# A change to a kernel

A Trainium2 kernel in raw Bass for eight cores. Each change is traced through the code before it is run; then its result is given, and at the end why.

## The inputs

From the reference program:

~~~python
kernel_name = 'mk_hybrid_d2_jaxref_r8_7bf472'
~~~

The reference program's inputs, by name, type and shape, before any split over the cores:

~~~text
L0_attn_a_hidden_states: float32 [4, 512, 256]
L0_attn_a_in_proj_w: float32 [512, 256]
L0_attn_a_gate_proj_w: float32 [512, 256]
L0_attn_a_out_proj_w: float32 [256, 512]
L0_attn_a_conv_weight: float32 [512, 4]
L0_attn_a_conv_bias: float32 [512]
L0_attn_a_dt_w: float32 [8, 64]
L0_attn_a_dt_b: float32 [8]
L0_attn_a_A_log: float32 [8, 64]
L0_attn_a_B: float32 [8, 64]
L0_attn_a_C: float32 [8, 64]
L0_attn_a_D: float32 [8, 64]
L0_attn_b_Wq: float32 [256, 256]
L0_attn_b_Wk: float32 [64, 256]
L0_attn_b_Wv: float32 [64, 256]
L0_attn_b_memory: float32 [64, 64]
L0_attn_b_memory_norm: float32 [64, 1]
L0_attn_b_memory_weight: float32 [1]
L0_ffn_SU_ug: float32 [256]
L0_ffn_SU_dp: float32 [1024]
L0_ffn_Wscale_ug: float32 [2048]
L0_ffn_Wscale_dp: float32 [256]
L0_ffn_W_up: float32 [1024, 256]
L0_ffn_W_gate: float32 [1024, 256]
L0_ffn_W_down: float32 [256, 1024]
L1_attn_a_W_c: float32 [256, 64]
L1_attn_a_b_c: float32 [64]
L1_attn_a_W_d: float32 [64, 768]
L1_attn_a_b_d: float32 [768]
L1_attn_a_W_o: float32 [256, 256]
L1_attn_a_b_o: float32 [256]
L1_attn_b_w_attn: float32 [256, 288]
L1_attn_b_w_out: float32 [256, 256]
L1_ffn_ln1_w: float32 [256]
L1_ffn_ln2_w: float32 [256]
L1_ffn_Wq: float32 [256, 256]
L1_ffn_Wk: float32 [256, 256]
L1_ffn_Wv: float32 [256, 256]
L1_ffn_Wo: float32 [256, 256]
L1_ffn_A: float32 [256, 16]
L1_ffn_B: float32 [16, 1024]
L1_ffn_W_in_base: float32 [1024, 256]
L1_ffn_W_up_base: float32 [1024, 256]
L1_ffn_W_down: float32 [256, 1024]
~~~

## The kernel

This version passes the check below. Parts that the changes do not touch are left out, as marked.

~~~python
from contextlib import ExitStack
import concourse.bass as bass
from concourse import mybir
P = 128
F32 = mybir.dt.float32
BF16 = mybir.dt.bfloat16
ALU = mybir.AluOpType
ACT = mybir.ActivationFunctionType
AX = mybir.AxisListType
CORES = 8
SEQS, T, D = 4, 512, 256
SHARERS = CORES // SEQS
TT = T // P
HALVES = 2
H = T // HALVES
HT = H // P
# ... lines 17 to 25 left out
HEADS = 16
QUADS = HEADS // 4
VW = 17
# ... lines 29 to 39 left out
LAST = len(MIXED) - 1
ATTENTION = ("local", "latent", "modulated", "shared")
ATTENDING = [l for l, kind in enumerate(MIXED) if kind in ATTENTION]
# ... lines 43 to 49 left out
    def at(self, key):
        return self.sem, self.values.get(key, 1)
# ... lines 52 to 56 left out
    def wait_free(self, pe):
        if self.last:
            pe.wait_ge((self.act if self.last == "act" else self.dve).sem, self.fills[self.last])
# ... lines 60 to 65 left out
def kind_of(l):
    return MIXED[l]
def hidden_stages(l, s):
    return [("hid", l, s, j) for j in range(FP)] + [("down", l, s), ("added", l, s)]
def front(l, s):
    kind = MIXED[l]
    parts = [(l, s, "k"), (l, s, "q")]
    stages = [("c", l, s)] if kind == "latent" else []
    if l == LAST:
        parts = [(l, s, "k")] + [(l, 0, "q")] * (s == HALVES - 1)
        stages = [("nT_own",)] * (s == HALVES - 1)
    for name in ("projection", "rest", "second", "parted"):
        stages += [(name, *p) for p in parts]
    stages.append(("values", l, s))
    return stages
def onward(l, s):
    kind = MIXED[l]
    stages = [("hT", l, s), ("out", l, s)] if kind in ("latent", "shared") else []
    if kind == "modulated":
        stages = [("hT", l, s), ("rank", l, s)] + hidden_stages(l, s)
    for l2 in range(l + 1, len(MIXED)):
        stages += [("stats", l2, s), ("norm", l2, s)]
        if MIXED[l2] == "modulated":
            stages.append(("rms", l2, s))
        stages.append(("nT", l2, s))
        if MIXED[l2] != "ffn":
# ... lines 92 to 97 stand in the diff
def weight(stage, weights):
    return weights.get(stage[0], 0.8)
def merged(first, second, lag, weights=DELAY, apart=False):
    out, a, b = [], 0.0, float(lag)
    first, second = list(first), list(second)
    while first or second:
        if first and (a <= b or not second):
            a, some = a + weight(first[0], weights), first
        else:
            b, some = b + weight(second[0], weights), second
        out.append(some.pop(0))
        if out[-1][0] == "down" and not apart:
            out.append(some.pop(0))
    return out
ORDER = [(l, s, g, i) for l in ATTENDING for s in range(1 if l == LAST else HALVES)
         for g in range(2 if MIXED[l] == "local" else 1) for i in range(4 * QUADS)]
FIRST = {(l, s, g): n for n, (l, s, g, i) in enumerate(ORDER) if i == 0}
QUAD_LIST = [(*o[:3], o[3] // 4) for o in ORDER if o[3] % 4 == 3]
GROUPS = [[(2, 0), (2, 1)], [(4, 0), (4, 1), (5, 0)], [(5, 1)], [(6, 0), (6, 1)], [(7, 0)]]
SPANS = []
for _g in GROUPS:
    _n = [n for n, o in enumerate(ORDER) if o[:2] in _g]
    SPANS.append((_n[0], _n[-1] + 1))
def span(n):
    return next((a, b) for a, b in SPANS if a <= n < b)
def in_span(n, m):
# ... lines 124 to 127 left out
def make_plan():
    plan = [(name, 0, s) for s in range(HALVES) for name in ("stats", "norm")]
    plan += [("nT", 0, s) for s in range(HALVES)] + [("ssm", 0)]
    plan += merged(onward(0, 0), onward(0, 1), 10, apart=True)
    later = {}
    gaps = {}
    def spread_out(stages, a, b, weights=WORK):
        total = sum(weight(x, weights) for x in stages)
        done = 0.0
        for x in stages:
            gaps.setdefault(a + min(int(done / total * (b - a)), b - a - 1), []).append(x)
            done += weight(x, weights)
    def cut(l, s, n):
        stages = onward(l, s)
        return stages[:n], stages[n:]
    for i in range(ELU_PARTS):
        gaps.setdefault(2 * (FIRST[2, 0, 0] + 2 + i), []).append(("elu", 2, 1, i))
    gaps.setdefault(2 * (FIRST[2, 0, 0] + 3 + ELU_PARTS), []).extend([("memory", 2, 1), ("remembered", 2, 1), ("fetch_small",)])
    for n in range(3 * DK):
        gaps.setdefault(2 * (FIRST[2, 0, 0] + 17 + 3 * n), []).append(("scale_mod", n))
    early, late2 = cut(2, 0, 3)
    spread_out(early, 2 * (FIRST[2, 1, 0] + 2), 2 * (FIRST[2, 1, 0] + 16))
    spread_out(onward(4, 0), 2 * (FIRST[4, 1, 0] + 2), 2 * (FIRST[5, 0, 0] - LEAD))
    early, late4 = cut(4, 1, 6)
    spread_out(early, 2 * (FIRST[5, 0, 0] + 2), 2 * (FIRST[5, 0, 0] + 14))
    between, late5 = cut(5, 0, 8)
    early, late5 = late5[:3], late5[3:]
    spread_out(early, 2 * (FIRST[5, 1, 0] + 2), 2 * (FIRST[5, 1, 0] + 14))
    early6, late6 = cut(6, 0, 6)
    spread_out(early6, 2 * (FIRST[6, 1, 0] + 2), 2 * (FIRST[6, 1, 0] + 14))
    after = {0: merged(late2, onward(2, 1), 7), 1: merged(late4, between, 0),
             2: merged(late5, onward(5, 1), 4),
             3: merged(late6, onward(6, 1), 4),
             4: [("hT", LAST, 0), ("rank", LAST, 0)] + hidden_stages(LAST, 0) + [("store",)]}
    for g, (a, b) in enumerate(SPANS):
        if g == 0:
            plan += [("elu", 2, 0, i) for i in range(ELU_PARTS)] + [("memory", 2, 0)]
        plan += [("early", n) for n in range(a, a + SPLIT) if split(n)]
        plan += [("ahead", n) for n in range(a, a + LEAD)] + [("remembered", 2, 0)] * (g == 0)
        for n in range(a, b):
# ... lines 168 to 174 stand in the diff
        return args[0]
    if name == "step" and in_span(args[0], args[0] + LEAD):
        return args[0] + LEAD
    return None
def peaks_at(stage):
    name, *args = stage
    if name not in ("ahead", "step_on"):
        return None
    m = args[0] + (LEAD if name == "step_on" else 0)
    a, b = span(args[0])
    if m % 4 == 0 and a < m <= b:
        return m // 4 - 1
    return None
def turned_at(stage):
    name, *args = stage
    if name == "last_quad":
        return args[0] // 4
    if name == "step_on":
        m = args[0] - 1
        if m > span(args[0])[0] and m % 4 == 0:
            return m // 4 - 1
    return None
def make_ring():
    ring, drained = {}, [-3, -2, -1]
    def take(key, at, until):
        i = drained.index(min(drained))
        assert drained[i] < at and key not in ring
        ring[key], drained[i] = i, until
    for n, stage in enumerate(PLAN):
        name, *args = stage
        m, at = rows_of(stage), 10 * n
        if m is not None:
            for t in range(HT):
                take(("rows", m, t), at + t, at + t)
        if name == "early":
            for t in range(HT):
                take(("early", *args, t), at + t, at + t)
        if name == "projection" and MIXED[args[0]] != "shared":
            take((name, *args), at + 2, 10 * PLAN.index(("rest", *args)))
        if name in ("nT", "hT", "c", "values", "out", "rank", "nT_own"):
# ... lines 215 to 220 stand in the diff
            take(("turned", turned_at(stage)), at + 4, at + 4)
    return ring
RING = make_ring()
HIDS = {stage[1:]: n for n, stage in enumerate([x for x in PLAN if x[0] == "hid"])}
def real(n):
    l, s, g, i = ORDER[n]
    return l != 5 or i % TT < HT * (s + 1)
def last_tile(l, s):
    return HT * (s + 1) - 1 if l == 5 else TT - 1
def first_query(l, s, kt):
    if l == 5:
        return max(0, kt - HT * s) * P
    return kt // 2 * P if l == LAST else 0
def last_key(l, s, t):
    if l == 5:
        return (HT * s + t + 1) * P
    return 2 * (t + 1) * P if l == LAST else T
def head_of_keys(kind, h):
    return {"local": h % 8, "shared": 0}.get(kind, h)
def build(nc, d, out, values):
    with ExitStack() as ctx:
        def sb(name, shape, dt=F32):
            return ctx.enter_context(nc.sbuf_tensor(name, shape, dt))
        def signal(name):
            return Signal(ctx.enter_context(nc.semaphore(name)), values.setdefault(name, {}))
        def bank(name, shape):
# ... lines 247 to 250 left out
            for k in shape[1:]:
                n *= k
            v = region[0:shape[0], at:at + n]
            if len(shape) == 3:
                v = v.rearrange("p (a b) -> p a b", a=shape[1])
            elif len(shape) == 4:
                v = v.rearrange("p (a b c) -> p a b c", a=shape[1], b=shape[2])
            return v, at + n
        ident = sb("ident", [P, P])
        ident_b = sb("ident_b", [P, P], BF16)
        causal = sb("causal", [P, 2, P], BF16)
        own_mask = sb("own_mask", [P, 2, 2, P], BF16)
        own_w = sb("own_w", [P, 2])
        conv_w = sb("conv_w", [P, CT, TAPS])
        ssm_vec = sb("ssm_vec", [P, 5, CT])
        decay = sb("decay", [P, CT])
        dt_w = sb("dt_w", [P, CT, SSM_HEADS])
        dt_b = sb("dt_b", [SSM_HEADS, 1])
        ff_sign = sb("ff_sign", [P, DK + FJ])
        mem_w = sb("mem_w", [P, 2])
        lat_c = sb("lat_c", [P, DK, P])
        lat_cb = sb("lat_cb", [P, 1])
        lat_rot = sb("lat_rot", [P, T])
        lat_d = sb("lat_d", [P, 3 * D])
        lat_db = sb("lat_db", [P, 2 * DK])
        lat_o = sb("lat_o", [P, DK, D])
        mod_a = sb("mod_a", [P, DK, RANK])
# ... lines 278 to 283 stand in the diff
            v, at = cut(wide[:, i, :], 0, [P, DK, FF])
            up_w.append(v)
            v, at = cut(wide[:, i, :], at, [P, DK, FF])
            gate_w.append(v)
            v, at = cut(wide[:, i, :], at, [P, FJ, D])
            down_w.append(v)
        small = sb("small", [P, 4490])
        ssm_in, at = cut(small, 0, [P, DK, INNER])
        ssm_gate, at = cut(small, at, [P, DK, INNER])
        ssm_out, at = cut(small, at, [P, CT, D])
        loc_q, at = cut(small, at, [P, DK, D])
        loc_kv, at = cut(small, at, [P, DK, 2, 64])
        loc_mem, at = cut(small, at, [P, DK, 4 * 65])
        mod_qkv, at = cut(small, 0, [P, DK, 3 * D])
        mod_b, at = cut(small, at, [RANK, FF])
        lat_vb, at = cut(small, at, [P, D])
        lat_ob, at = cut(small, at, [P, D])
        sh_q, at = cut(wide[:, 0, :], 0, [P, DK, 2, D])
        sh_o, at = cut(wide[:, 0, :], at, [P, DK, D])
        sh_k, at = cut(wide[:, 0, :], at, [P, DK, 2, P])
        sh_v, at = cut(wide[:, 0, :], at, [P, DK, 16])
        sh_rot, at = cut(wide[:, 0, :], at, [P, 2, T])
        x_own, at = cut(wide[:, 0, :], at, [P, HT, D])
        nrm_own, at = cut(wide[:, 0, :], at, [P, HT, D])
        nT_own, at = cut(wide[:, 0, :], at, [P, DK, H])
        modT, at = cut(wide[:, 0, :], at, [RANK, H])
        rankT, at = cut(wide[:, 0, :], at, [RANK, HALVES, H])
        x = sb("x", [P, TT, D])
        nrm = sb("nrm", [P, TT, D])
        nT = sb("nT", [P, DK, T])
# ... lines 314 to 320 left out
        values_ = [sb(f"values{i}", [P, TT, HEADS, VW]) for i in range(2)]
# ... lines 322 to 332 left out
        probs = sb("probs", [P, 2, 4, H])
# ... lines 334 to 337 left out
        oT = sb("oT", [P, 2, H])
# ... lines 339 to 348 left out
        sx, at = cut(q_all, 0, [P, CT, T])
        sg, at = cut(q_all, at, [P, CT, T])
        sa, at = cut(q_all, at, [P, 2, T])
        su, at = cut(q_all, at, [P, 2, T])
        comb, at = cut(q_all, at, [P, CT, T])
# ... lines 354 to 358 left out
        stage_ug, at = cut(k_all, 0, [P, 2, DK * FF])
        stage_ug = stage_ug.rearrange("p w (k f) -> p w k f", k=DK)
        stage_down, at = cut(k_all, at, [P, FJ, D])
        stage_wo, at = cut(k_all, at, [P, DK, D])
        had, at = cut(k_all, at, [P, P])
        ff_out, at = cut(k_all, at, [P, 1, D])
        ff_scale = probs[:, :, :, :].rearrange("p a b t -> p (a b t)").rearrange("p (w f) -> p w f", w=2)
        score = [bank(f"score{i}", [P, 2, T]) for i in range(2)]
        single = [bank(f"row{i}", [P, T]) for i in range(3)]
# ... lines 368 to 389 left out
        stacked = [{w: signal(f"stacked_{w}{s}") for w in "qk"} for s in range(HALVES)]
        pool_stacked = signal("pool_stacked")
        peak_in = [signal(f"peak_in{i}") for i in range(2)]
        ones_ready = signal("ones_ready")
        joined = signal("joined")
        peak_parts = signal("peak_parts")
        pv_done = signal("pv_done")
        sigma_in = signal("sigma_in")
        sigma_act = signal("sigma_act")
        sigma_ready = signal("sigma_ready")
        silu_done = signal("silu_done")
        mod_done = signal("mod_done")
        conv_tap = signal("conv_tap")
        skipped = signal("skipped")
        conv_out = signal("conv_out")
        ssm_x = signal("ssm_x")
        ssm_dve = signal("ssm_dve")
        ssm_act = signal("ssm_act")
        dt_ready = signal("dt_ready")
        decays = signal("decays")
        comb_ready = signal("comb_ready")
        dve_link = signal("dve_link")
        pool_link = signal("pool_link")
        butterfly = signal("butterfly")
        scaled = signal("scaled")
        folded = signal("folded")
        oa_ready = signal("oa_ready")
# ... lines 417 to 422 stand in the diff
            return slice(HT * s, HT * s + HT)
        def tokens(s):
            return slice(H * s, H * s + H)
        def by_half(b):
            return b.t[:, :].rearrange("p (c t) -> p c t", c=2)
        def keys_of(l):
            return k_stack[ATTENDING.index(l) % 2]
        def queries(l, s, g):
            return q_pairs[s][:, HEADS * g:HEADS * g + HEADS, :] if MIXED[l] == "local" else q_alone[s]
        def values_at(l):
            return values_[ATTENDING.index(l) % 2]
        def part_of(s, what):
            return 2 * s + (what == "k")
        def elu_input(l, what):
            return MIXED[l] == "local" and what == "q"
        def rest_at(l, s, what):
            if MIXED[l] == "shared" or elu_input(l, what):
                return rest_ready.at((l, s, what))
            return ring("projection", l, s, what).dve.at(("proj", l, s, what))
        def rows_in(l, what):
            return 64 if MIXED[l] == "local" and what == "k" else P
        def columns_in(l, what):
            return H if what == "k" and MIXED[l] in ("local", "shared") else 2 * H
        def stack(engine, l, s, what, level):
            kind, n = MIXED[l], part_of(s, what)
            if level:
                engine.wait_ge(*(second_part if level == 1 else part_ready).at((l, s, what)))
# ... lines 450 to 455 left out
            if kind == "local" and level == 0:
                engine.wait_ge(*ones_ready.at((l, s, "zeros" if what == "q" else "k")))
            for r, term in enumerate(TERMS8 if kind == "local" else TERMS16):
# ... lines 459 to 461 left out
                rows = slice(r * w, (r + 1) * w)
                src = part[0:rows_in(l, what), n, level, 0:columns_in(l, what)]
                if what == "k" and kind in ("local", "shared"):
                    dst = keys_of(l)[rows, 0:8, tokens(s)]
                elif what == "k":
                    dst = keys_of(l)[rows, :, tokens(s)]
                elif kind == "local":
                    dst = q_pairs[s][rows, :, :]
                else:
                    dst = q_alone[s][rows, :, :]
                sig = pool_stacked if on_pool(s, what, level) else stacked[s][what]
                engine.dma_start(dst, src).then_inc(*sig.next(l, 16))
# ... lines 474 to 480 left out
        with nc.Block() as block:
            @block.tensor
            def _(pe):
                def product(dst, pairs):
                    for i, (w, v) in enumerate(pairs):
                        last = nc.tensor.matmul(dst, w, v, start=i == 0, stop=i == len(pairs) - 1)
# ... lines 487 to 493 left out
                def nT_(l, s):
                    if l == 0 and s == 0:
                        pe.wait_ge(*ident_in.at("ident"))
                    b = ring("nT", l, s)
                    b.wait_free(pe)
                    pe.wait_ge(*nrm_ready.at((l, s)))
                    to_channels(b, nrm, HT * s).then_inc(*b.fill(("nT", l, s), "act"))
# ... lines 501 to 511 left out
                def latent_c(l, s):
                    b = ring("c", l, s)
                    pe.wait_ge(*resident.at("all"))
                    pe.wait_ge(*ring("nT", l, s).act.at(("nT", l, s)))
                    b.wait_free(pe)
                    product(b.t[:, 0:H], [(lat_c[:, k, :], nT[:, k, tokens(s)]) for k in range(DK)])\
                        .then_inc(*b.fill(("c", l, s), "dve"))
                def projection(l, s, what):
# ... lines 520 to 525 left out
                    src, cols = (nT_own, slice(0, H)) if own else (nT, tokens(s))
# ... lines 527 to 530 left out
                    else:
                        pe.wait_ge(*ring("nT", l, s).act.at(("nT", l, s)))
                    if kind == "shared":
                        b, w = score[1], sh_q if what == "q" else sh_k
                        b.wait_free(pe)
                        for r in range(2):
                            for c in range(DK if what == "q" else 1):
                                last = product(b.t[:, r, c * H:c * H + H],
# ... lines 539 to 543 left out
                    for c in range(DK):
                        o = (what == "k") * D + c * P
                        dst = by_half(b)[:, c, :]
# ... lines 547 to 550 left out
                        elif kind == "local":
                            last = product(dst, [(loc_q[:, k, c * P:c * P + P], src[:, k, cols]) for k in range(DK)])
                        elif kind == "latent":
                            last = product(dst, [(lat_d[:, o:o + P], rotated[:, cols])])
                        else:
                            last = product(dst, [(mod_qkv[:, k, o:o + P], src[:, k, cols]) for k in range(DK)])
                    last.then_inc(*b.fill(("proj", l, s, what), "act" if elu_input(l, what) else "dve"))
                def values_of(l, s):
# ... lines 559 to 561 left out
                    for t in range(HT):
                        ts = slice((HT * s + t) * P, (HT * s + t + 1) * P)
                        dst = by_half(b)[:, t, :]
                        if kind == "local":
                            last = product(dst[:, 0:64], [(nT[:, k, ts], loc_kv[:, k, 1, :]) for k in range(DK)])
                        elif kind == "latent":
                            last = product(dst, [(rotated[:, ts], lat_d[:, 2 * D:])])
                        elif kind == "shared":
                            last = product(dst[:, 0:16], [(nT[:, k, ts], sh_v[:, k, :]) for k in range(DK)])
                        else:
                            last = product(dst, [(nT[:, k, ts], mod_qkv[:, k, 2 * D:]) for k in range(DK)])
                    last.then_inc(*b.fill(("v", l, s), "dve" if kind == "latent" else "act"))
                def memory(l, s):
                    pe.wait_ge(*sigma_ready.at((l, s)))
                    b = score[1]
# ... lines 577 to 580 left out
                def row_scores(m, t):
# ... lines 582 to 587 left out
                    b = ring("rows", m, t)
                    k0, keys = H if split(m) else 0, last_key(l, s, t)
# ... lines 590 to 599 left out
                    last.then_inc(*b.fill(("rows", m, t), "dve"))
                def early_scores(m):
# ... lines 602 to 605 left out
                    for t in range(HT):
                        b = ring("early", m, t)
                        b.wait_free(pe)
                        nc.tensor.matmul(b.t[:, 0:H], queries(l, s, g)[0:STACK, h, t * P:t * P + P],
                                         keys_of(l)[0:STACK, head_of_keys(MIXED[l], h), 0:H], start=True, stop=True)\
                            .then_inc(*b.fill(("early", m, t), "dve"))
                def turn_peaks(q):
# ... lines 613 to 617 left out
                    for t in range(HT):
                        pe.wait_ge(*ring("rows", m, t).dve.at(("rows", m, t)))
                    nc.tensor.transpose(b.t[0:4 * HT, 0:P], peaks[:, q % 2, :, :].rearrange("p h t -> p (h t)"),
                                        ident[:, :]).then_inc(*b.fill(("peaks", q), "act"))
                def scores(n):
# ... lines 623 to 630 left out
                    b = score[n % 2]
# ... lines 632 to 643 left out
                def values_product(n):
# ... lines 645 to 655 left out
                    pe.wait_ge(*score[n % 2].act.at(("exp", n)))
                    for c in range(4):
                        hk = head_of_keys(kind, 4 * j + c)
                        last = nc.tensor.matmul(b.t[32 * c:32 * c + VW, q0:H], values_at(l)[:, kt, hk, :],
# ... lines 660 to 670 left out
                def out_product(l, s):
# ... lines 672 to 675 left out
                    for t in range(HT):
                        ts = slice((HT * s + t) * P, (HT * s + t + 1) * P)
                        last = product(by_half(b)[:, t, :], [(hT[:, k, ts], w[:, k, :]) for k in range(DK)])
                    last.then_inc(*b.fill(("out", l, s), "dve"))
                def mlp_input(l, s):
                    return (nT_own, slice(0, H)) if l == LAST else (nT, tokens(s))
                def rank(l, s):
# ... lines 683 to 686 left out
                    product(b.t[0:RANK, H:2 * H], [(mod_a[:, k, :], src[:, k, cols]) for k in range(DK)])
                    pe.wait_ge(*ring("hT", l, s).act.at(("hT", l, s)))
                    product(b.t[0:RANK, 0:H], [(mod_oa[:, k, :], hT[:, k, tokens(s)]) for k in range(DK)])\
                        .then_inc(*b.fill(("rank", l, s), "dve"))
                def hid(l, s, j):
# ... lines 692 to 694 left out
                    if j == 0:
# ... lines 696 to 698 left out
                        else:
                            pe.wait_ge(*folded.at("ug"))
                            pe.wait_ge(*ring("nT", l, s).act.at(("nT", l, s)))
                    b = score[HIDS[l, s, j] % 2]
                    b.wait_free(pe)
                    for c in range(2):
                        o = slice((2 * j + c) * P, (2 * j + c + 1) * P)
                        ts = slice(c * H, c * H + H)
                        terms = [(gate_w[i][:, k, o], src[:, k, cols]) for k in range(DK)]
                        if kind == "modulated":
                            terms.append((mod_b[:, o], rankT[:, s, :]))
# ... lines 710 to 712 left out
                def down(l, s):
# ... lines 714 to 718 left out
                    for t in range(HT):
                        for j in range(FJ):
                            if t == 0 and j % 2 == 0:
                                pe.wait_ge(*score[HIDS[l, s, j // 2] % 2].dve.at(("hid", l, s, j // 2)))
# ... lines 723 to 725 left out
                def fold_wide(w, k):
                    b, src = score[1], (up_w, gate_w)[w][0]
# ... lines 728 to 732 left out
                def fold_down(i):
                    b = score[1]
# ... lines 735 to 741 left out
                def wo_a():
                    b = single[2]
# ... lines 744 to 749 left out
                def ssm(l):
                    pe.wait_ge(*ssm_w_in.at("all"))
                    for s in range(HALVES):
                        pe.wait_ge(*ring("nT", l, s).act.at(("nT", l, s)))
                    for c in range(CT):
                        b = single[(c + 2) % 3]
                        b.wait_free(pe)
                        product(b.t[:, :], [(ssm_in[:, k, c * P:c * P + P], nT[:, k, :]) for k in range(DK)])\
                            .then_inc(*b.fill(("ssm_x", c), "act"))
                    for c in range(CT):
                        b = score[c // 2]
                        if c % 2 == 0:
                            b.wait_free(pe)
                        last = product(b.t[:, c % 2, :], [(ssm_gate[:, k, c * P:c * P + P], nT[:, k, :]) for k in range(DK)])
# ... lines 764 to 766 left out
                    b = single[2]
# ... lines 768 to 775 left out
                    pe.wait_ge(*dt_ready.at(l))
                    out_bank = score[0]
                    def to_heads(c):
                        b = single[c % 2]
                        b.wait_free(pe)
                        nc.tensor.matmul(b.t[:, :], spread[:, c, :], dt8, start=True, stop=True)\
                            .then_inc(*b.fill(("dtc", c), "dve"))
                    def to_out(c):
                        if c == 0:
                            out_bank.wait_free(pe)
                        pe.wait_ge(*comb_ready.at(c))
                        for t in range(TT):
                            last = nc.tensor.matmul(out_bank.t[:, t // 2, t % 2 * D:t % 2 * D + D], comb[:, c, t * P:t * P + P],
                                                    ssm_out[:, c, :], start=c == 0 and t % 2 == 0, stop=c == CT - 1 and t % 2 == 1)
                        if c == CT - 1:
                            last.then_inc(*out_bank.fill(("out", l), "dve"))
                    for c in range(CT):
                        to_heads(c)
                        if c == 2:
                            wo_a()
                        if c >= 2:
                            to_out(c - 2)
                        if c in (1, 2):
                            fold_wide(*folds[c])
                    to_out(CT - 2)
                    fold_wide(*folds[CT - 1])
# ... lines 802 to 809 stand in the diff
                            scores(args[0])
                        if m is not None:
                            row_scores(m, 0)
                            row_scores(m, 1)
                    if name in ("step_on", "last_quad"):
                        n = args[0] - (name == "step_on")
                        if (name == "last_quad" or in_span(args[0], n)) and real(n):
                            values_product(n)
                    if peaks_at(stage) is not None:
                        turn_peaks(peaks_at(stage))
                    if turned_at(stage) is not None:
                        turn_out(turned_at(stage))
                    stages = {"ssm": ssm, "nT": nT_, "nT_own": nT_own_, "c": latent_c, "projection": projection,
                              "values": values_of, "memory": memory, "hT": hT_, "out": out_product, "rank": rank,
                              "hid": hid, "down": down, "early": early_scores}
                    if name in stages:
                        stages[name](*args)
            @block.vector
            def _(dve):
                def link(ins):
                    ins.then_inc(*dve_link.next("link"))
                    dve.wait_ge(dve_link.sem, dve_link.count)
                def drain(b, ins, key="d"):
                    ins.then_inc(*b.dve.next(key))
                    dve.wait_ge(b.dve.sem, b.dve.count)
                def var(l, s):
# ... lines 836 to 845 left out
                def own_half(dst, s, src):
                    link(nc.vector.tensor_scalar(dst[:, s, :], src[:, HT * s, :], own_w[:, 0:1], None, op0=ALU.mult))
                    return nc.vector.scalar_tensor_tensor(dst[:, s, :], src[:, HT * s + 1, :], own_w[:, 1:2], dst[:, s, :],
                                                          ALU.mult, ALU.add)
                def norm(l, s):
                    dve.wait_ge(*rstd_ready.at((l, s)))
                    if l:
                        dve.wait_ge(*ring("nT", l - 1, s).filled.at(("nT", l - 1, s)))
# ... lines 854 to 872 left out
                def rotate_shared(l, s, what):
# ... lines 874 to 876 left out
                    heads = c // H
                    b, e, r = score[1], exact[:, i, 0:c], rest[:, i, 0:c]
                    e3, r3 = (v.rearrange("p (c t) -> p c t", c=heads) for v in (e, r))
                    rot = [sh_rot[:, k, tokens(s)].unsqueeze(1).broadcast_to([P, heads, H]) for k in range(2)]
# ... lines 881 to 891 left out
                def left_over(l, s, what):
# ... lines 893 to 908 left out
                    if MIXED[l] == "latent":
                        for k in range(DK):
                            cols = slice(k * H, k * H + H)
# ... lines 912 to 921 left out
                def elu(l, s, i):
                    e, r = exact[:, s, :], heads_out[:, tiles(s), :].rearrange("p t d -> p (t d)")
                    y = sigma[:, :, :].rearrange("p c t -> p (c t)")
                    if i == 0:
                        if s:
                            dve.wait_ge(*score[1].filled.at(("mem", l, s - 1)))
# ... lines 928 to 931 left out
                    elif i < ELU_PARTS - 1:
                        n = T // (ELU_PARTS - 3)
                        cols = slice((i - 2) * n, (i - 1) * n)
# ... lines 935 to 940 left out
                def memory_add(l, s):
                    b = score[1]
                    dve.wait_ge(*b.filled.at(("mem", l, s)))
                    dve.wait_ge(*prep_act.at("memory"))
# ... lines 945 to 951 left out
                def rotate(l, s):
# ... lines 953 to 955 left out
                    nc.vector.scalar_tensor_tensor(rotated[:, tokens(s)], b.t[:, 0:H], lat_cb[:, :], lat_rot[:, tokens(s)],
# ... lines 957 to 968 left out
                def row_peaks(m, t):
                    l, s, g, h = ORDER[m]
                    b = ring("rows", m, t)
                    dve.wait_ge(*b.filled.at(("rows", m, t)))
                    keys = last_key(l, s, t) - (H if split(m) else 0)
                    ins = nc.vector.tensor_reduce(peaks[:, m // 4 % 2, h % 4, t:t + 1], b.t[:, 0:keys], AX.X, ALU.max, negate=True)
                    if not (split(m) and h % 4 == 3 and t == HT - 1):
                        ins.then_inc(*b.dve.next(("rows", m, t)))
                        return
                    drain(b, ins, ("rows", m, t))
                    v, n = peaks[:, m // 4 % 2, :, :], m - 3 - span(m)[0]
                    nc.vector.tensor_tensor(v, v, early_peaks[:, n:n + 4, :], ALU.min).then_inc(*joined.next(m // 4))
                def early_peaks_of(m):
                    for t in range(HT):
                        b = ring("early", m, t)
                        dve.wait_ge(*b.filled.at(("early", m, t)))
                        nc.vector.tensor_reduce(early_peaks[:, m - span(m)[0], t:t + 1], b.t[:, 0:H], AX.X, ALU.max, negate=True)\
                            .then_inc(*b.dve.next(("early", m, t)))
                def finish_quad(q):
# ... lines 988 to 999 left out
                    if kind == "local" and j == QUADS - 1:
                        cols = slice(g * P, g * P + P)
# ... lines 1002 to 1011 left out
                def rank(l, s):
                    b = ring("rank", l, s)
                    dve.wait_ge(*mod_done.at((l, s)))
                    nc.vector.scalar_tensor_tensor(rankT[:, s, :], b.t[0:RANK, H:2 * H], 0.1, modT[:, :],
                                                   ALU.mult, ALU.mult).then_inc(*b.dve.next(("rank", l, s)))
                def hid(l, s, j):
                    n = HIDS[l, s, j]
                    b = score[n % 2]
# ... lines 1020 to 1025 left out
                def added(l, s):
                    b = ring("down", l, s)
                    dve.wait_ge(*b.filled.at(("down", l, s)))
                    dst = x_own[:, :, :] if l == LAST else x[:, tiles(s), :]
                    drain(b, nc.vector.tensor_tensor(dst, dst, by_half(b), ALU.add), ("down", l, s))
                def wo_a():
                    dve.wait_ge(*single[2].filled.at("oa"))
                    nc.vector.tensor_copy(mod_oa[:, :, :], single[2].t[:, 0:DK * RANK].rearrange("p (k r) -> p k r", k=DK))\
                        .then_inc(*single[2].dve.next("oa"))
                    dve.wait_ge(*single[2].dve.at("oa"))
# ... lines 1036 to 1039 left out
                def ssm(l):
# ... lines 1041 to 1046 left out
                    for c in range(CT):
                        dve.wait_ge(*conv_tap.at(c))
                        dve.wait_ge(*single[(c + 2) % 3].act.at(("ssm_x", c)))
# ... lines 1050 to 1059 left out
                    b = single[2]
# ... lines 1061 to 1073 left out
                    for c in range(CT):
                        b = single[c % 2]
# ... lines 1076 to 1087 left out
                    b = score[0]
# ... lines 1089 to 1095 left out
                stages = {"stats": var, "norm": norm, "rms": rms_norm, "ssm": ssm, "c": rotate, "projection": rotate_shared,
                          "rest": left_over, "parted": third, "values": latent_values, "remembered": memory_add,
                          "out": add_out, "rank": rank, "hid": hid, "added": added, "elu": elu,
                          "early": early_peaks_of}
                for stage in PLAN:
                    name, *args = stage
                    m = rows_of(stage)
# ... lines 1103 to 1105 left out
                    if turned_at(stage) is not None:
                        finish_quad(turned_at(stage))
# ... lines 1108 to 1110 left out
            def _(act):
                def evacuate(b, key, dst):
                    act.wait_ge(*b.filled.at(key))
                    nc.scalar.activation(dst, by_half(b), ACT.Copy).then_inc(*b.act.next(key))
                def first(l, s, what):
# ... lines 1116 to 1127 left out
                    elif kind == "latent":
                        for k in range(DK):
                            cols = slice(k * H, k * H + H)
# ... lines 1131 to 1146 left out
                def values_of(l, s):
# ... lines 1148 to 1154 left out
                    if kind == "local":
                        dst, src = vs[:, :, 0:8, 0:8], vt[:, :, 0:64].rearrange("p t (h d) -> p t h d", h=8)
                    elif kind == "shared":
                        dst, src = vs[:, :, 0, 0:16], vt[:, :, 0:16]
                    else:
                        dst, src = vs[:, :, :, 0:16], vt.rearrange("p t (h d) -> p t h d", h=HEADS)
                    nc.scalar.activation(dst, src, ACT.Copy).then_inc(*b.act.next(("v", l, s)))
                def step(n):
                    l, s, g, i = ORDER[n]
                    q0 = first_query(l, s, i % TT)
                    b = score[n % 2]
# ... lines 1166 to 1181 left out
                def out_quad(q):
# ... lines 1183 to 1186 left out
                    nc.scalar.activation(oT[:, q % 2, :], pv.t[:, 0:H], ACT.Copy).then_inc(*pv.act.next(q))
                def hid(l, s, j):
                    n = HIDS[l, s, j]
                    b = score[n % 2]
# ... lines 1191 to 1195 left out
                def rank(l, s):
                    b = ring("rank", l, s)
                    act.wait_ge(*b.filled.at(("rank", l, s)))
                    nc.scalar.activation(modT[:, :], b.t[0:RANK, 0:H], ACT.Tanh).then_inc(*mod_done.next((l, s)))
                def fold_wide(w, k):
                    b = score[1]
# ... lines 1202 to 1204 left out
                def fold_down(i):
                    b = score[1]
# ... lines 1207 to 1211 left out
                def ssm(l):
# ... lines 1213 to 1217 left out
                    for c in range(CT):
                        if c >= 2:
                            to_x(c - 2)
                        b = single[(c + 2) % 3]
# ... lines 1222 to 1230 left out
                    for i in range(2):
                        b = score[i]
# ... lines 1233 to 1235 left out
                    nc.scalar.activation(mem_w[:, 0:1], mem_w[:, 0:1], ACT.Sigmoid).then_inc(*prep_act.next("memory"))
# ... lines 1237 to 1248 left out
                    for c in range(CT):
                        b = single[c % 2]
# ... lines 1251 to 1260 left out
                stages = {"nT": lambda l, s: evacuate(ring("nT", l, s), ("nT", l, s), nT[:, :, tokens(s)]),
# ... lines 1262 to 1265 left out
                for stage in PLAN:
                    name, *args = stage
                    if name == "step" and real(args[0]):
                        step(args[0])
# ... lines 1270 to 1273 left out
                    if peaks_at(stage) is not None:
                        peaks_out(peaks_at(stage))
# ... lines 1276 to 1278 left out
            def _(pool):
                before = []
                def alone(sig, key, op, *args, **more):
                    if before:
                        pool.wait_ge(*before[-1])
                    op(*args, **more).then_inc(*sig.next(key))
                    before.append((sig.sem, sig.count))
                def rsqrt(dst, src, key, s):
                    pool.wait_ge(*var_ready.at(key))
                    alone(rstd_ready, key, nc.gpsimd.tensor_tensor, dst[:, tiles(s)], src[:, tiles(s)],
                          minus_half[:, tiles(s)], ALU.pow)
                def rms_of(l, s):
                    ts, key = tiles(s), (l, s, "rms")
                    alone(pool_link, key, nc.gpsimd.tensor_tensor, rms_in[:, ts], mv[:, ts, 1], rstd[:, ts], ALU.mult)
                    alone(pool_link, key, nc.gpsimd.tensor_tensor, rms_in[:, ts], rms_in[:, ts], rstd[:, ts], ALU.mult)
                    alone(pool_link, key, nc.gpsimd.tensor_scalar, rms_in[:, ts], rms_in[:, ts], 1e-6, None, op0=ALU.add)
                    alone(rstd_ready, key, nc.gpsimd.tensor_tensor, rms[:, ts], rms_in[:, ts], minus_half[:, ts], ALU.pow)
                def combine(src, dst, key):
                    alone(pool_link, key, nc.gpsimd.tensor_tensor, dst[0], src[0], src[1], ALU.add)
                    alone(butterfly, key, nc.gpsimd.tensor_tensor, dst[1], src[0], src[1], ALU.subtract)
                def clear(l, s):
                    kind = MIXED[l]
                    pool.wait_ge(*nrm_ready.at((l, s)))
                    if kind == "local":
                        alone(ones_ready, (l, s, "zeros"), nc.gpsimd.memset, q_flat[s][64:STACK, 2048:], 0.0)
                        return
                    n = 1 if kind == "shared" else HEADS
                    alone(ones_ready, (l, s), nc.gpsimd.memset, key_words(l, s)[:, 0:n][STACK:STACK + 3], TWO_ONES)
                def key_words(l, s):
                    return k_flat[ATTENDING.index(l) % 2].rearrange("p (h t) -> p h t", h=HEADS)[:, :, P * s:P * s + P]
                def clear_first(l, s):
                    words = key_words(l, s)[:, 0:8]
                    alone(ones_ready, (l, s, "k"), nc.gpsimd.memset, words[64:STACK], 0.0)
                    alone(ones_ready, (l, s), nc.gpsimd.memset, words[STACK:STACK + 3], TWO_ONES)
                    alone(ones_ready, (l, s, "first zeros"), nc.gpsimd.memset, q_flat[s][64:STACK, 0:2048], 0.0)
                def prepare():
                    for v in values_:
                        alone(ones_set, "ones", nc.gpsimd.memset, v[:, :, :, :], 1.0)
                    pool.wait_ge(*fold_in.at("all"))
                    for w in range(2):
                        src, dst = stage_ug[:, w], (up_w, gate_w)[w][0]
                        combine([src[:, k, :] for k in range(DK)], [dst[:, k, :] for k in range(DK)], ("ug", w))
                    pool.wait_ge(*down_in.at("all"))
                    src, dst = stage_down, down_w[0]
                    for bit in (1, 2, 4):
                        a, b = (v.rearrange("p (a two b) d -> p two a (b d)", two=2, b=bit) for v in (src, dst))
                        combine([a[:, 0], a[:, 1]], [b[:, 0], b[:, 1]], "down")
                        src, dst = dst, src
                    for w, k in folds:
                        pool.wait_ge(*score[1].act.at(("fold", w, k)))
                        v = (up_w, gate_w)[w][0][:, k, :]
                        alone(folded, "ug", nc.gpsimd.tensor_tensor, v, v, ff_scale[:, w, :], ALU.mult)
                def scale_down():
                    for i in range(2):
                        pool.wait_ge(*score[1].act.at(("fold_down", i)))
                        v = down_w[0][:, 4 * i:4 * i + 4, :]
                        alone(folded, "down", nc.gpsimd.tensor_tensor, v, v, ff_out[:, :, :].broadcast_to([P, 4, D]), ALU.mult)
                def scale_mod(n):
                    wt, i = ((gate_w[1], 1), (up_w[1], 1), (mod_qkv, 0))[n // DK]
                    k = n % DK
                    pool.wait_ge(*(mod_in if i else small_in).at("all"))
                    alone(scaled, "all", nc.gpsimd.tensor_scalar, wt[:, k, :], wt[:, k, :], mod_ln[:, i, k:k + 1], None,
                          op0=ALU.mult)
                def peaks_split(q):
                    pool.wait_ge(*ring("peaks", q).act.at(("peaks", q)))
                    m, p = peak_rest[:, q % 2, :], peak_part[:, q % 2, :, :]
                    alone(pool_link, q, nc.gpsimd.tensor_tensor, m, m, p[:, 0, :], ALU.subtract)
# ... lines 1346 to 1351 stand in the diff
                        rsqrt(rstd, veps, tuple(args), args[1])
                        if MIXED[args[0]] == "modulated":
                            rms_of(*args)
                    if name == "nT" and args == [1, 0]:
                        scale_down()
                        for s in range(HALVES):
                            clear_first(2, s)
                    if name == "nT" and MIXED[args[0]] in ATTENTION:
                        clear(*args)
                    if name == "ssm":
                        prepare()
                    if name == "scale_mod":
                        scale_mod(*args)
                    if name in LEVELS and on_pool(*args[1:], LEVELS.index(name)):
                        stack(pool, *args, LEVELS.index(name))
                    if peaks_at(stage) is not None:
                        peaks_split(peaks_at(stage))
            @block.sync
            def _(sp):
                def fetch(sig, key, pairs):
                    for dst, src in pairs:
                        sp.dma_start(dst, src).then_inc(*sig.next(key, 16))
                def peak_rows(q):
                    l, s, g, j = QUAD_LIST[q]
                    sp.wait_ge(*peak_parts.at(q))
                    for r in range(3):
                        sp.dma_start(queries(l, s, g)[STACK + r:STACK + r + 1, 4 * j:4 * j + 4, :], peak_part[:, q % 2, r, :])\
                            .then_inc(*peak_in[q % 2].next(q, 16))
                def whole(pairs):
                    return [(dst[tuple(slice(None) for _ in dst.shape)], d[name]) for dst, name in pairs]
# ... lines 1382 to 1396 left out
                for stage in PLAN:
                    name, *args = stage
                    if name in LEVELS and not on_pool(*args[1:], LEVELS.index(name)):
                        stack(sp, *args, LEVELS.index(name))
                    if peaks_at(stage) is not None:
                        peak_rows(peaks_at(stage))
                    if name == "fetch_small":
                        for s in range(HALVES):
                            sp.wait_ge(*score[1].filled.at(("mem", 2, s)))
# ... lines 1406 to 1421 left out
def kernel(**inputs):
# ... lines 1423 to 1429 left out
    def rows(a):
# ... lines 1431 to 1444 left out
    dt_w = np.zeros((P, CT, SSM_HEADS), f32)
    spread = np.zeros((SSM_HEADS, CT, P), f32)
# ... lines 1447 to 1450 left out
    loc_mem = np.zeros((8, 4, 4, 2, 4, 65), f32)
    for q in range(4):
        loc_mem[:, q, :, :, q, 0:64] = get(b, "memory").reshape(4, 2, 8, 64).transpose(2, 0, 1, 3)
# ... lines 1454 to 1463 left out
    arrays = {
# ... lines 1465 to 1474 left out
        "ff_scale": rows(get(f, "Wscale_ug")).reshape(P, 2, FF),
        "ff_sign": np.concatenate([get(f, "SU_ug").reshape(DK, P), get(f, "SU_dp").reshape(FJ, P)]).T,
        "ff_out": rows(get(f, "Wscale_dp")).reshape(P, 1, D),
        "loc_q": tiles(two_tiles(get(b, "Wq").T, 8)),
        "loc_kv": np.stack([tiles(dims_first(get(b, "Wk").T, 1, 8, 8)), tiles(get(b, "Wv").T)], 2),
        "loc_mem": loc_mem.reshape(P, 2, 4 * 65), "mem_w": rows(np.repeat(get(b, "memory_weight"), 2)),
# ... lines 1481 to 1486 left out
        "lat_vb": rows(get(a, "b_d")[2 * D:]), "lat_o": tiles(get(a, "W_o")), "lat_ob": rows(get(a, "b_o")),
# ... lines 1488 to 1502 left out
    for core in range(CORES):
        seq, mine = divmod(core, SHARERS)
        mask = np.zeros((P, 2, 2, P), f32)
        mask[:, :, mine, :] = masks
        mask[:, :, mine + 1:, :] = -1e38
        own = np.zeros((P, 2), f32)
        own[:, mine] = 1
        maps.append({**arrays, "in_x": np.ascontiguousarray(x[seq]), "in_own_mask": mask.astype(bf16), "in_own_w": own})
# ... lines 1511 to 1522 left out
~~~

## The check

Each version is built for the chip and then run in the instruction-level simulator with its race detector on. The run must end, and the outputs must be finite and agree with the reference within bounds. A version can fail by a data race, a semaphore race, a deadlock, NaN or inf, wrong values, a read of memory that it has not written, or a refusal by the build. The simulator fills memory that was never written with NaN and refuses most reads of bytes that still belong to an earlier tile.

## Change 1, to the kernel above

~~~diff
--- before.py
+++ after.py
@@ -92,6 +92,8 @@
             return stages + front(l2, s)
         stages += hidden_stages(l2, s)
     return stages
+WARM = {("memory", 2, 0): 3, ("ahead", 0): 10, ("early", 64): 2, ("ahead", 64): 2, ("nT", 5, 0): 3, ("step", 85): 4,
+        ("nT", 6, 1): 2, ("ahead", 128): 3, ("nT", 7, 1): 3, ("ahead", 160): 6}
 WORK = {"hid": 3.4, "down": 3.4, "projection": 1.7, "values": 1.7, "out": 1.7, "memory": 3}
 DELAY = {"hid": 3.4, "down": 3.4, "projection": 2, "values": 1.7, "out": 3, "memory": 3, "stats": 3, "norm": 3, "rms": 2, "nT": 2.5,
          "hT": 2.5, "rest": 1.5, "second": 1, "parted": 1.5, "rank": 3, "c": 2, "added": 1}
@@ -168,7 +170,13 @@
             plan += [("step", n), *gaps.get(2 * n, []), ("step_on", n), *gaps.get(2 * n + 1, [])]
         plan += [("last_quad", b - 1)] + after[g]
     return plan
-PLAN = make_plan()
+def kept_warm(plan):
+    out = []
+    for stage in plan:
+        out += [("warm", *stage)] * (stage in WARM) + [stage]
+    assert len(out) == len(plan) + len(WARM)
+    return out
+PLAN = kept_warm(make_plan())
 def rows_of(stage):
     name, *args = stage
     if name == "ahead":
@@ -215,6 +223,9 @@
             take((name, *args), at + 2, at + 2)
         if name == "down":
             take((name, *args), at + 2, 10 * PLAN.index(("added", *args)))
+        if name == "warm":
+            for i in range(3):
+                take((name, *args, i), at + i, at + i)
         if peaks_at(stage) is not None:
             take(("peaks", peaks_at(stage)), at + 3, at + 3)
         if turned_at(stage) is not None:
@@ -278,6 +289,7 @@
         mod_oa = sb("mod_oa", [P, DK, RANK])
         mod_ln = sb("mod_ln", [P, 2, DK])
         minus_half = sb("minus_half", [P, TT])
+        warm_in = sb("warm_in", [P, H])
         wide = sb("wide", [P, 2, 6144])
         up_w, gate_w, down_w = [], [], []
         for i in range(2):
@@ -417,6 +429,7 @@
         ones_set = signal("ones_set")
         prep_act = signal("prep_act")
         result_out = signal("result_out")
+        warm_set = signal("warm_set")
         def ring(*key):
             return single[RING[key]]
         def tiles(s):
@@ -802,8 +815,20 @@
                     to_out(CT - 1)
                     for i in range(2):
                         fold_down(i)
+                def warm(*place):
+                    pe.wait_ge(*warm_set.at("zeros"))
+                    score[0].wait_free(pe)
+                    for b in single:
+                        b.wait_free(pe)
+                    banks = [score[0].t[:, 0, :], *[b.t[:, :] for b in single]]
+                    for n in range(WARM[place]):
+                        for r, dst in enumerate(banks):
+                            rows = slice(32 * r, 32 * r + VW)
+                            nc.tensor.matmul(dst[:, 0:H], warm_in[rows, 0:P], warm_in[rows, :], start=True, stop=True)
                 for stage in PLAN:
                     name, *args = stage
+                    if name == "warm":
+                        warm(*args)
                     if name in ("ahead", "step"):
                         m = rows_of(stage)
                         if name == "step" and real(args[0]):
@@ -1346,6 +1371,7 @@
                     alone(pool_link, q, nc.gpsimd.tensor_copy, p[:, 1, :], m)
                     alone(peak_parts, q, nc.gpsimd.tensor_tensor, p[:, 2, :], m, p[:, 1, :], ALU.subtract)
                 alone(pool_link, "half", nc.gpsimd.memset, minus_half[:, :], -0.5)
+                alone(warm_set, "zeros", nc.gpsimd.memset, warm_in[:, :], 0.0)
                 for stage in PLAN:
                     name, *args = stage
                     if name == "stats":
~~~

### Trace

1. Hunks in order.
 - `WARM`: ten plan stages mapped to repeat counts.
 - `kept_warm` puts a stage `("warm", *stage)` in front of each, asserts the length, and redefines `PLAN`.
 - `make_ring` lets a warm stage take three ring entries, at `at`, `at+1` and `at+2`.
 - `warm_in`: SBUF [128, 256] fp32, 1024 B per partition.
 - `warm_set`: one new semaphore.
 - `warm` on the tensor queue waits for the zeros, for `score[0]` and for every `single`, then writes four banks with no increment.
 - Pool gains a memset of `warm_in` before its plan loop.

2. Is the new stage name picked up elsewhere by accident? For `("warm", "memory", 2, 0)` the name is "warm". `peaks_at` wants "ahead" or "step_on", `turned_at` wants "last_quad" or "step_on", and `HIDS` filters on "hid". The printed tests on the other queues compare the name with other strings. Ring keys `("warm", ..., i)` are distinct. The hidden tail of `rows_of` handles "step", as its printed head handles "ahead". Only the tensor queue acts on the stage.

3. Does each key occur exactly once in the plan? `ORDER` holds 64 entries for layer 2 (two halves, two groups, 16 heads), then 64–95 for layer 4, 96–127 for layer 5, 128–159 for layer 6 and 160–175 for layer 7. `SPANS` begin at 0, 64, 112, 128 and 160. So ahead 0, 64, 128 and 160 each open a span, and step 85 lies in layer 4, half 1. `("memory", 2, 0)` is added once, for g == 0. `("early", 64)` needs `split(64)`, whose body is left out. The three nT stages come once each from `onward`. The count of ten holds if `split(64)` is true.

4. Who writes `warm_in` before it is read? `alone(warm_set, "zeros", nc.gpsimd.memset, warm_in[:, :], 0.0)` writes all 128 partitions. The tensor queue does `pe.wait_ge(*warm_set.at("zeros"))`, value 1, met by that one increment. Pool reaches this memset after one other memset and waits on nothing from the tensor queue. No NaN enters.

5. Operands. For r = 3, `rows` is 96..112: stationary [17, 128], moving [17, 256], output [128, 256] fp32, which is 1024 B inside one 2 KiB bank. The TensorE page of the Trainium skill gives row tiles at 0/32/64/96, so the starts are legal by that rule. `score[0].t[:, 0, :]` is the first bank of its pair.

6. Do different row tiles meet in one bank? The Trainium skill's PSUM page makes two TensorE writes from different row tiles into one bank an error. Here r = 0 always writes `score[0]`, and r = 1, 2, 3 write `single[0]`, `single[1]`, `single[2]`. Repeats n = 0, 1 and the last use the same pairing, so each bank sees one row tile within a warm run. Most real products afterwards contract over taller operands, and they wait for nothing from the warm run. Matmuls start and complete in program order, by the TensorE page, and the printed collision case is tiles of one tiling mode.

7. Can a warm write hit data that is still being read? `wait_free` waits on the reader's semaphore up to `self.fills[self.last]`, the count of fills meant for that reader. Before step 85, `score[0]` last held `scores(84)`, read by the exp of step 84. Where ACT and VectorE both read a bank, as in `rank`, the fill is tagged "dve" and VectorE waits for `mod_done` from ACT. Nothing later reads the zeros, as each next use opens with `start=True`. Warm does not call `fill`, so no count shifts.

8. Could the new waits deadlock? A bank filled by "projection" stays live until "rest". If warm falls between those two, the tensor queue waits for VectorE, while VectorE may wait for rows that come after warm. The ring assertion does not exclude this. With one bank live to a later stage, the three takes can choose one free bank at `at` and again at `at+2`, since `drained[i] < at` then holds. So the places must be checked.

9. Memory 2,0 and ahead 0: `onward(0, 0)` and `onward(0, 1)` end with whole fronts for layer 2, so every rest is done. Early 64, ahead 64, ahead 128 and ahead 160 follow complete `after` lists or a last quad. At nT 6,1 the other half's front is layer 6, shared, and its projections use `score[1]`. At nT 7,1, `late6` is projection, rest, second, parted, values. With lag 4 the first three come out before hT of half 1, so nothing is live.

10. nT 5,0 precedes its own projections, and `onward(4, 0)` is the only list spread there. Recently filled ring banks hold rows, peaks, turned, `hT` or `out` data, all drained within their own stages by VectorE or ACT. The exp of an even step needs values products issued earlier. No cycle.

11. Step 85 is the delicate place. `onward(4, 0)` is spread from half-gap 164 to 2 * (96 - `LEAD`). In `WORK` units projections start at 5.7 and 7.4, rests at 9.1 and 9.9, of 15.6. Step 85 cuts after half-gap 169. With LEAD 5 the width is 18 and the first projection falls in 170, after the warm. With LEAD 10 the width is 8 and both rests land by 169, before it. With LEAD 8 the width is 12, the projections land in 168 and 169, and the first rest in 171. That would leave VectorE waiting for the rows of step 85 behind the warm: a cycle. `LEAD` is left out, so this stays open.

12. Space: 1 KiB more per partition and one semaphore. The total cannot be formed from the printed lines.

13. Weighing. Data, bank and row-tile hazards close by the `wait_free` calls and the one-tile-per-bank pairing. The riskiest new access is the write of all three `single` banks before step 85. The wait on each bank makes it safe for data, and only certain values of `LEAD` would turn that wait into a deadlock. No printed line establishes such a value. A pass is the likelier result, with deadlock the main alternative.

Verdict before the run: it passes the check (chance of passing: 69 in 100).

### Result

The version passed the check. It also gave the right result on a Trainium2 chip.

## Why change 1 passed

A near version failed with a data race:

~~~text
PsumBankConflict: PSUM bank conflict (core 0): PE WRITE(row1) and the earlier PE WRITE(row1) both use PSUM bank 5, partitions 0-31, and nothing orders them: the earlier instruction is PE instruction #207 and engine PE is only synchronized with PE instructions through #196. PSUM collision: two Tensor Engine matmuls from different row tiles (stationary operands at SBUF partitions 64 and 96, tiling mode 32x128) write the same PSUM bank quadrant (partitions 0-127 and 0-127) without ordering. The PE array runs different row tiles of one tiling mode concurrently; on trn2 this is NRT error 1004 (PSUM_COLLISION) at 4 or more fp32 columns per matmul and silently wrong sums at 1-2 columns.
[cut]
~~~

From that version to this one:

~~~diff
--- before.py
+++ after.py
@@ -225,5 +225,5 @@
             take((name, *args), at + 2, 10 * PLAN.index(("added", *args)))
         if name == "warm":
-            for i in range(2):
+            for i in range(3):
                 take((name, *args, i), at + i, at + i)
         if peaks_at(stage) is not None:
@@ -819,9 +819,7 @@
                     pe.wait_ge(*warm_set.at("zeros"))
                     score[0].wait_free(pe)
-                    banks = [score[0].t[:, 0, :], score[0].t[:, 1, :]]
-                    for i in range(2):
-                        b = ring("warm", *place, i)
+                    for b in single:
                         b.wait_free(pe)
-                        banks.append(b.t[:, :])
+                    banks = [score[0].t[:, 0, :], *[b.t[:, :] for b in single]]
                     for n in range(WARM[place]):
                         for r, dst in enumerate(banks):
~~~

The easiest place to break is the bank each row tile writes. `warm_in[rows, 0:P]` starts at partition 0, 32, 64 or 96, and no warm matmul increments a semaphore, so nothing later can wait for one directly. The Trainium skill's PSUM page and the message state the deciding rule: two TensorE writes from different row tiles of one tiling mode must not meet unordered in one bank quadrant.

Here `banks = [score[0].t[:, 0, :], *[b.t[:, :] for b in single]]` fixes the pairing at all ten places: rows 0 to `score[0]`, 32, 64 and 96 to the three `single` banks in order. A repeat, or a later warm run, meets only its own row tile there.

The near version took its last two banks from `ring("warm", *place, i)`, so a bank could carry r = 2 in one run and r = 3 in another. Its message names stationary partitions 64 and 96, exactly those two, with PE synchronized only through #196 while the earlier write is #207. `wait_free` covers earlier readers, not a warm write issued after the bank's last fill. Likely the pair is the runs at `("memory", 2, 0)` and `("ahead", 0)`: if nothing takes a bank between them, the second run's i = 1 gets the first run's i = 0 bank. The message does not name the stages.

The trace in hindsight. The forecast was right. Step 6 decided it: `r = 0 always writes score[0]` and each other r has one `single` bank, which holds across warm runs as well as within one. The numbers of steps 3, 9 and 11 recount correctly. One detail in step 2 is false: it calls the tail of `rows_of` hidden, but the listing prints it, `return args[0] + LEAD` for a step inside its span. Its conclusion stands, since a warm stage still gets `None`. Step 6's "taller operands" rests partly on `RANK`, whose value is left out; step 10's order of the values products also rests on left-out lines. The result settles step 11's doubt: with the real `LEAD`, the wait before step 85 closes no cycle. It settles `split(64)` in step 3 too, as the length assertion held, and the space left open in step 12.

To carry over. When filler matmuls from several row tiles are added without increments, check which bank each row tile writes at every place they run, not only within one run. A rotating bank choice can bring two row tiles into one bank with nothing between them.
